# TensorEngine's wait for the last chunk of gathered rows in each group, rewritten without run-time branches

A Trainium2 kernel in raw Bass, reviewed for correctness before it was run.

## The reference

~~~python
import numpy as np
import jax
import jax.numpy as jnp
def _softmax(x, axis=-1):
    return jax.nn.softmax(x, axis=axis)
def _gelu(x):
    return jax.nn.gelu(x, approximate=True)
def _silu(x):
    return jax.nn.silu(x)
def _sigmoid(x):
    return jax.nn.sigmoid(x)
def _layernorm(x, axis=-1, eps=1e-05):
    m = jnp.mean(x, axis=axis, keepdims=True)
    v = jnp.var(x, axis=axis, keepdims=True)
    return (x - m) / jnp.sqrt(v + eps)
def _scatter_add(tgt, idx, src, axis=0):
    return tgt.at[idx].add(src)
def _segment_sum(src, seg, n):
    return jax.ops.segment_sum(src, seg, n)
kernel_name = 'mk_gnn_ffn_d1_gnn_r8_6d8924'
def setup_inputs(seed: int=0):
    np.random.seed(seed)
    _w = jnp.asarray
    def _rec_inputs():
        import jax
        import jax.numpy as jnp
        _gk = jax.random.key(seed)
        x = -0.0003713 + 1 * jax.random.normal(jax.random.fold_in(_gk, 1), (6250, 256), jnp.float32)
        src = jax.random.randint(jax.random.fold_in(_gk, 2), (200000,), 0, 6250, jnp.int32)
        dst = jax.random.randint(jax.random.fold_in(_gk, 3), (200000,), 0, 6250, jnp.int32)
        _o = jnp.argsort(dst, stable=True)
        src = src[_o]
        dst = dst[_o]
        edge_type_8 = jax.random.randint(jax.random.fold_in(_gk, 12), (200000,), 0, 8, jnp.int32)
        return (x, src, dst, edge_type_8)
    x, src, dst, edge_type_8 = _rec_inputs()
    def _L0_gnn_setup():
        import jax, jax.numpy as jnp
        import numpy as np
        N, E, D, R, L = (6250, 31250, 256, 8, 3)
        key = jax.random.key(seed)
        k = jax.random.split(key, 7)
        scale = 1.0 / np.sqrt(D)
        x = jax.random.normal(k[0], (N, D), dtype=jnp.float32)
        edge_index = jax.random.randint(k[1], (2, E), 0, N, dtype=jnp.int64)
        edge_type = jax.random.randint(k[2], (E,), 0, R, dtype=jnp.int64)
        W_rel = jax.random.normal(k[3], (L, R, D, D), dtype=jnp.float32) * scale
        W_root = jax.random.normal(k[4], (L, D, D), dtype=jnp.float32) * scale
        bias = jax.random.normal(k[5], (L, D), dtype=jnp.float32) * 0.02
        return {'x': x, 'edge_index': edge_index, 'edge_type': edge_type, 'W_rel': W_rel, 'W_root': W_root, 'bias': bias}
    _L0_gnn_all = _L0_gnn_setup()
    _L0_gnn_in = {k: v for k, v in _L0_gnn_all.items() if k in ('W_rel', 'W_root', 'bias')}
    del _L0_gnn_all
    def _L0_ffn_setup():
        import jax, jax.numpy as jnp
        import numpy as np
        EPS = 1e-08
        key = jax.random.key(seed)
        kx, kw, kb = jax.random.split(key, 3)
        B, S, K, N = (64, 512, 256, 256)
        x = jax.random.normal(kx, (B, S, K), dtype=jnp.float32)
        bound_w = np.sqrt(6.0 / K) / np.sqrt(1.0 + 5.0)
        weight = jax.random.uniform(kw, (N, K), dtype=jnp.float32, minval=-bound_w, maxval=bound_w)
        bound_b = 1.0 / np.sqrt(K)
        bias = jax.random.uniform(kb, (N,), dtype=jnp.float32, minval=-bound_b, maxval=bound_b)
        return {'x': x, 'weight': weight, 'bias': bias}
    _L0_ffn_all = _L0_ffn_setup()
    _L0_ffn_in = {k: v for k, v in _L0_ffn_all.items() if k in ('weight', 'bias')}
    del _L0_ffn_all
    return {'x': x, 'src': src, 'dst': dst, 'edge_type_8': edge_type_8, 'L0_gnn_W_rel': _L0_gnn_in['W_rel'], 'L0_gnn_W_root': _L0_gnn_in['W_root'], 'L0_gnn_bias': _L0_gnn_in['bias'], 'L0_ffn_weight': _L0_ffn_in['weight'], 'L0_ffn_bias': _L0_ffn_in['bias']}
def reference(x, src, dst, edge_type_8, L0_gnn_W_rel, L0_gnn_W_root, L0_gnn_bias, L0_ffn_weight, L0_ffn_bias):
    import jax
    import jax.numpy as jnp
    def _L0_gnn_ref(x, edge_index, edge_type, W_rel, W_root, bias):
        import jax, jax.numpy as jnp
        import numpy as np
        N, E, D, R, L = (6250, 31250, 256, 8, 3)
        src, dst = (edge_index[0], edge_index[1])
        n_layers = W_rel.shape[0]
        for l in range(n_layers):
            xr = jnp.einsum('nd,rde->rne', x, W_rel[l])
            msg = xr[edge_type, src]
            agg = jax.ops.segment_sum(msg, dst, num_segments=x.shape[0])
            x = jax.nn.relu(agg + x @ W_root[l] + bias[l])
        return x
    def _L0_ffn_ref(x, weight, bias):
        import jax, jax.numpy as jnp
        import numpy as np
        EPS = 1e-08
        orig_shape = x.shape
        K = weight.shape[1]
        xf = x.reshape(-1, K)
        log_x = jnp.log(jnp.abs(xf) + EPS)
        x_sign = jnp.sign(xf)
        log_w = jnp.log(jnp.abs(weight) + EPS)
        w_sign = jnp.sign(weight)
        mx = jnp.max(log_x, axis=-1, keepdims=True)
        mw = jnp.max(log_w, axis=-1, keepdims=True)
        acc = jnp.einsum('mk,nk->mn', jnp.exp(log_x - mx), jnp.exp(log_w - mw))
        log_out = jnp.log(acc) + mx + mw.T
        out_sign = jnp.sign(jnp.einsum('mk,nk->mn', x_sign, w_sign))
        out = out_sign * jnp.exp(log_out) + bias
        return out.reshape(orig_shape[:-1] + (weight.shape[0],))
    edge_index = jnp.stack([src, dst])
    x = x + _L0_gnn_ref(_layernorm(x, axis=-1), edge_index, edge_type_8, L0_gnn_W_rel, L0_gnn_W_root, L0_gnn_bias)
    x = x + _L0_ffn_ref(_layernorm(x, axis=-1)[None], L0_ffn_weight, L0_ffn_bias)[0]
    return x
_drawn_inputs = setup_inputs
def setup_inputs(seed=0):
    import zlib
    import numpy as np
    out = dict(_drawn_inputs(seed))
    spreads = {}
    factors = {'L0_gnn_bias': 8.0, 'L0_ffn_bias': 200.0}
    for name, (base, spread) in spreads.items():
        noise = np.random.default_rng([zlib.crc32(name.encode()), seed]).standard_normal(out[name].shape)
        drawn = base * np.exp(spread * noise) if base else spread * noise
        out[name] = jnp.asarray(drawn.astype(out[name].dtype))
    for name, factor in factors.items():
        out[name] = (out[name] * factor).astype(out[name].dtype)
    return out
~~~

## The kernel before

This version passed the check below.

Parts that the change does not touch are left out, as marked.

~~~python
from contextlib import ExitStack
import concourse.bass as bass
from concourse import mybir
N, D, E, R, L = 6250, 256, 200000, 8, 3
P = 128
KH = D // P
TILES = -(-N // P)
LAST_ROWS = N - (TILES - 1) * P
NP_ = TILES * P
CH = 3
TE = CH * P
TPG = 9
GROUPS = -(-E // (TE * TPG))
TRIPLES = GROUPS * TPG
CHUNKS = TRIPLES * CH
WIN = 16
SLOTS = P + WIN
BLOCKS = -(-TRIPLES // P)
FULL_BLOCKS = TRIPLES // P
LAST_TRIPLES = TRIPLES - FULL_BLOCKS * P
FULL_TRIPLES = E // TE
TAIL = E - FULL_TRIPLES * TE
BATCH = 3
BATCHES = TPG // BATCH
AHEAD = TPG
NO_TYPE = 1 << 17
META = 13
XC = 6
XCHUNKS = 8
FETCHED = GROUPS // 2 - 1
HALF = P // 2
LOADS = 32
QUARTERS = P // LOADS
SLOW_FETCHED = (GROUPS - 2) // QUARTERS
LN_EPS = 1e-5
LOG_EPS = 1e-8
assert TRIPLES == FULL_TRIPLES + 2 and 0 < TAIL < TE and BLOCKS == FULL_BLOCKS + 1 and TILES == XC * XCHUNKS + 1
assert WIN * R == P and GROUPS > TILES and GROUPS == 2 * FETCHED + 2 and GROUPS == QUARTERS * SLOW_FETCHED + 2
def gnn_ffn(nc, x, src, dst, etype, w_rel, w_root, gnn_bias, ffn_w, ffn_b, out):
    fp32, bf16 = mybir.dt.float32, mybir.dt.bfloat16
    i32, u32 = mybir.dt.int32, mybir.dt.uint32
    ALU = mybir.AluOpType
    ACT = mybir.ActivationFunctionType
    AX = mybir.AxisListType.X
    DVE, PE, SCALAR = mybir.EngineType.DVE, mybir.EngineType.PE, mybir.EngineType.Activation
    SP = mybir.EngineType.SP
    ds = bass.ds
    tables = [nc.dram_tensor(f"node_table{i}", [NP_, D], fp32, kind="Internal").ap() for i in range(2)]
    span_dram = nc.dram_tensor("triple_span", [2, BLOCKS * P], fp32, kind="Internal").ap()
    meta_dram = nc.dram_tensor("group_meta", [GROUPS, META], i32, kind="Internal").ap()
    place_dram = nc.dram_tensor("group_place", [GROUPS, 3], fp32, kind="Internal").ap()
    end_dram = nc.dram_tensor("tile_end", [TILES, 1], i32, kind="Internal").ap()
    ctx = ExitStack()
    with ctx:
        def sb(name, shape, dt):
            return ctx.enter_context(nc.sbuf_tensor(name, shape, dt))
        def at(name, shape, dt, base, offset=0):
            return nc.alloc_sbuf_tensor_at(name, shape, dt, offset=base + offset)
        def sem(name):
            return ctx.enter_context(nc.semaphore(name))
# ... lines 61 to 140 left out
        diag = sb("diag", [P, KH, P], fp32)
        slow_rows = at("slow_rows", [LOADS, 2 * QUARTERS, D // 2], fp32, slow_at)
        assert QUARTERS * D * 4 <= KH * (D * 6 + P * 4)
        ones = sb("ones", [P, P], fp32)
        banks = [ctx.enter_context(nc.psum_tensor(f"bank{i}", [P, 512], fp32)) for i in range(8)]
# ... lines 146 to 204 left out
        far_fetched = [[sem(f"far_fetched{l}_{h}") for h in range(2)] for l in range(L)]
        far_copied = sem("far_copied")
        slow_fetched = [sem(f"slow_fetched{l}") for l in range(L)]
        slow_copied = sem("slow_copied")
        last_gathered = sem("last_gathered")
        gathered = [sem(f"gathered{k}") for k in range(TPG)]
        onehot_ready = sem("onehot_ready")
# ... lines 212 to 235 left out
        dve_mark, act_mark = sem("dve_mark"), sem("act_mark")
        sp_mark, pe_mark = sem("sp_mark"), sem("pe_mark")
        x_res_loaded = sem("x_res_loaded")
        x1_ready = sem("x1_ready")
# ... lines 240 to 245 left out
        sgnT_ready = sem("sgnT_ready")
        lns_ready = sem("lns_ready")
        osgn_ready = sem("osgn_ready")
        out_done = sem("out_done")
        out_stored = sem("out_stored")
        x_chunks = [(c * XC, (c + 1) * XC) for c in range(XCHUNKS - 1)] + [((XCHUNKS - 1) * XC, TILES)]
        x_full = x[0:(TILES - 1) * P, :].rearrange("(t p) d -> p t d", p=P)
        FULL_EDGES = FULL_BLOCKS * P * TE
        REST = FULL_TRIPLES - FULL_BLOCKS * P
        block = ctx.enter_context(nc.Block())
        @block.sync
        def _(sp):
            def load_weights(l):
                for h in range(KH):
                    sp.dma_start(wrel[:, h, :].rearrange("p (r e) -> p r e", r=R),
                                 w_rel[ds(l, 1), :, h * P:(h + 1) * P, :].rearrange("o r p e -> (o p) r e")).then_inc(rel_loaded, 16)
            for c, (lo, hi) in enumerate(x_chunks):
                end = min(hi, TILES - 1)
                sp.dma_start(x_in[:, lo:end, :], x_full[:, lo:end, :]).then_inc(x_loaded[c], 16)
            sp.wait_ge(x_padded, 1)
            sp.dma_start(x_in[0:LAST_ROWS, TILES - 1, :], x[(TILES - 1) * P:N, :]).then_inc(x_loaded[-1], 16)
            sp.wait_ge(edges_padded, 2)
            for to, of in ((dst_raw, dst), (type_raw, etype)):
                sp.dma_start(to[:, 0:FULL_BLOCKS, :], of[0:FULL_EDGES].rearrange("(b p e) -> p b e", p=P, e=TE)).then_inc(edges_loaded, 16)
                sp.dma_start(to[0:REST, FULL_BLOCKS, :], of[FULL_EDGES:FULL_TRIPLES * TE].rearrange("(p e) -> p e", e=TE)).then_inc(edges_loaded, 16)
                sp.dma_start(to[REST:REST + 1, FULL_BLOCKS, 0:TAIL], of[FULL_TRIPLES * TE:E].unsqueeze(0)).then_inc(edges_loaded, 16)
            sp.dma_start(dst_raw[REST:REST + 1, FULL_BLOCKS, TAIL:TE], dst[E - (TE - TAIL):E].unsqueeze(0)).then_inc(edges_loaded, 16)
            sp.dma_start(dst_raw[REST + 1:REST + 2, FULL_BLOCKS, :], dst[E - TE:E].unsqueeze(0)).then_inc(edges_loaded, 16)
            sp.dma_start(w_raw[:, :, :], ffn_w.rearrange("(h p) k -> p h k", p=P)).then_inc(ffn_loaded, 16)
            sp.dma_start(bias_bc[:, :, :], gnn_bias.unsqueeze(0).to_broadcast([P, L, D])).then_inc(biases_loaded, 16)
            sp.dma_start(fbias_bc[:, :], ffn_b.unsqueeze(0).to_broadcast([P, D])).then_inc(biases_loaded, 16)
            for c, (lo, hi) in enumerate(x_chunks):
                sp.wait_ge(xn_ready, hi)
                sp.dma_start(tables[0][lo * P:hi * P, :].rearrange("(t p) d -> p t d", p=P), x_in[:, lo:hi, :]).then_inc(first_stored, 16)
            sp.wait_ge(span_taken, 1)
            sp.dma_start(span_dram.rearrange("m (b p) -> (m b) p", p=P), span_rows[:, :]).then_inc(span_stored, 16)
            sp.wait_ge(span_stored, 16)
            for m in range(2):
                sp.dma_start(span9[:, m, :], span_dram[m, 0:TRIPLES].rearrange("(g k) -> g k", k=TPG)).then_inc(span_loaded, 16)
            sp.wait_ge(turned, 11)
            load_weights(0)
            full_groups = src[0:(GROUPS - 2) * TPG * TE].rearrange("(g e) -> g e", e=TPG * TE)
            sp.dma_start(far_idx[0:1, :].rearrange("o (g e) -> o g e", e=P),
                         full_groups[1::2, TPG * TE - P:TPG * TE].unsqueeze(0)).then_inc(far_idx_loaded, 16)
            groups_too = src[0:(GROUPS - 1) * TPG * TE].rearrange("(g e) -> g e", e=TPG * TE)
            sp.dma_start(far_idx[1:2, 0:SLOW_FETCHED * P].rearrange("o (g e) -> o g e", e=P),
                         groups_too[QUARTERS::QUARTERS, TPG * TE - P:TPG * TE].unsqueeze(0)).then_inc(far_idx_loaded, 16)
            for l in range(L):
                sp.dma_start(wroot[:, l, :, :], w_root[ds(l, 1), :, :].rearrange("o (h p) e -> (o p) h e", p=P)).then_inc(root_loaded, 16)
            sp.wait_ge(meta_ready, 1)
            sp.dma_start(meta_dram, g_meta[:, :]).then_inc(meta_stored, 16)
            sp.dma_start(place_dram, g_place[:, :]).then_inc(meta_stored, 16)
            sp.wait_ge(meta_stored, 16 * 2)
            sp.dma_start(meta_row[:, :], meta_dram.rearrange("g m -> (g m)").unsqueeze(0)).then_inc(meta_loaded, 16)
            sp.dma_start(place_bc[:, :, :], place_dram.unsqueeze(0).to_broadcast([P, GROUPS, 3])).then_inc(place_loaded, 16)
            sp.wait_ge(ends_ready, 1)
            sp.dma_start(end_dram, tile_i[:, :]).then_inc(ends_stored, 16)
            sp.wait_ge(ends_stored, 16)
            sp.dma_start(end_row[0:1, 1:TILES + 1], end_dram.rearrange("t o -> (t o)").unsqueeze(0)).then_inc(ends_loaded, 16)
            sp.wait_ge(first_stored, 16 * XCHUNKS)
            def fetch(layer):
                sp.wait_ge(far_idx_loaded, 32)
                with sp.Fori(0, FETCHED) as i:
                    sp.wait_ge(far_copied, i * 2 + (layer * 2 * FETCHED + 2))
                    sp.sem_inc(sp_mark, 1)
                    for q in range(P // LOADS):
                        _, nodes = nc.values_load_multi_w_load_instructions(
                            far_idx[0:1, ds(i * P + q * LOADS, LOADS)], engines=[SP], min_val=0, max_val=N - 1,
                            skip_runtime_bounds_check_because="sources are nodes")
                        for m in range(LOADS):
                            p = q * LOADS + m
                            sp.dma_start(far_rows[p:p + 1, :].rearrange("o (a b) -> o a b", a=2),
                                         tables[layer % 2][ds(nodes[m], 1), :].rearrange("o (a b) -> o a b", a=2)
                                         ).then_inc(far_fetched[layer][p // HALF], 16)
            fetch(0)
            for layer in range(L - 1):
                sp.wait_ge(out_ready, (layer + 1) * GROUPS + 1)
                sp.wait_ge(stored, 16 * TILES * (layer + 1) + 16)
                load_weights(layer + 1)
                fetch(layer + 1)
            sp.wait_ge(out_stored, 16 * TILES + 16)
        @block.gpsimd
        def _(pool):
            count = [0]
            def step(ins):
                count[0] += 1
                ins.then_inc(setup, 1)
                pool.wait_ge(setup, count[0])
            def iota_to(to, of, pattern, base, by_partition):
                step(pool.iota(of, pattern=pattern, base=base, channel_multiplier=by_partition))
                step(pool.tensor_copy(to, of))
            pool.memset(src_raw[:, FULL_BLOCKS, :], 0).then_inc(src_padded, 1)
            pool.memset(dst_raw[:, FULL_BLOCKS, :], 0).then_inc(edges_padded, 1)
            pool.memset(type_raw[:, FULL_BLOCKS, :], NO_TYPE).then_inc(edges_padded, 1)
            step(pool.memset(ident[:, :], 1.0))
            step(pool.affine_select(ident[:, :], ident[:, :], pattern=[[1, P]], compare_op=ALU.is_equal,
                                    fill=0.0, base=0, channel_multiplier=-1))
            pool.tensor_copy(ident_bf[:, :], ident[:, :]).then_inc(ident_ready, 1)
            pool.wait_ge(src_loaded, 16 * 5)
            pool.tensor_copy(src_f, src_raw[:, :, :]).then_inc(src_ready, 1)
            iota_to(tile_code[:, :], iota_i[:, :], [[P * R, TILES], [1, R]], 0, 0)
            iota_to(node_code[:, :], iota_i[:, 0:P], [[R, P]], 0, 0)
            iota_to(own_place[:, :], iota_i[:, 0:1], [[0, 1]], 0, 1)
            iota_to(tile_f[:, 0:1], iota_i[0:TILES, 0:1], [[0, 1]], P, P)
            iota_to(tile_f[:, 1:2], iota_i[0:TILES, 0:1], [[0, 1]], 1, 1)
            iota_to(g_f[:, 0:1], iota_i[0:GROUPS, 0:1], [[0, 1]], 0, 1)
            iota_to(by_tile[:, :], iota_i[0:TILES, 0:GROUPS], [[1, GROUPS]], 1, 0)
            step(pool.iota(iota_i[:, 0:P], pattern=[[1, P]], base=0, channel_multiplier=0))
            pool.sem_inc(iota_ready, 1)
            pool.wait_ge(idx_ready, 1)
            for layer in range(L):
                if layer == 0:
                    pool.wait_ge(first_stored, 16 * XCHUNKS)
                else:
                    pool.wait_ge(stored, 16 * TILES * layer + 16)
                for g in range(GROUPS):
                    for k in range(TPG if g < GROUPS - 1 else TPG - 1):
                        n = layer * TRIPLES + g * TPG + k
                        if n >= TPG:
                            pool.wait_ge(seg_ready, n - TPG + 1)
                        fetched = g % 2 or (layer and g and g % QUARTERS == 0)
                        for j in range(CH - 1 if fetched and k == TPG - 1 else CH):
                            s = (k * CH + j) * D
                            pool.indirect_dma_start(
                                rows[:, s:s + D], None, tables[layer % 2],
                                bass.IndirectOffsetOnAxis(ap=idx[:, g * TPG + k, j:j + 1], axis=0),
                            ).then_inc(last_gathered if k * CH + j == TPG * CH - 1 else gathered[k], 16)
        @block.tensor
        def _(pe):
            pe.sem_inc(xT_ps_ready, 1)
            pe.sem_inc(out_ready, 1)
            extras = pe.alloc_register("pe_extras")
            pe.reg_mov(extras, 0)
            owed = pe.alloc_register("pe_owed")
            pe.reg_mov(owed, 0)
            def products(to, of, hot, k=0, hot_k=0):
                for h in range(KH):
                    for j in range(CH):
                        s = (k * CH + j) * D + h * P
                        last = nc.tensor.matmul(to[:, h, :], of[:, s:s + P], hot[:, hot_k * CH + j, :], start=(j == 0), stop=(j == CH - 1))
                return last
            def last_rows(layer, g):
                k = TPG - 1
                copied = layer * 2 * FETCHED
                pe.wait_ge(gathered[k], (g + layer * (GROUPS - 1)) * (16 * (CH - 1)) + 16 * (CH - 1))
                with pe.If(g % 2 > 0):
                    pe.wait_ge(far_copied, g + (copied + 3))
                    pe.sem_inc(pe_mark, 1)
                with pe.Else():
                    if layer == 0:
                        pe.wait_ge(last_gathered, g * 8 + 16)
                    else:
                        before = 16 * (GROUPS // 2) + (layer - 1) * 16 * (SLOW_FETCHED + 1)
                        with pe.If(g % QUARTERS > 0):
                            pe.wait_ge(last_gathered, g * 4 + (before + 24))
                            pe.sem_inc(pe_mark, 1)
                        with pe.Else():
                            pe.wait_ge(last_gathered, before + 16)
                            pe.wait_ge(slow_copied, g + ((layer - 1) * QUARTERS * SLOW_FETCHED + QUARTERS))
                            pe.sem_inc(pe_mark, 1)
                    pe.sem_inc(pe_mark, 1)
            def rows_of(layer, g, k):
                gg = g + layer * GROUPS
                if k < TPG - 1:
                    pe.wait_ge(gathered[k], gg * (16 * CH) + 16 * CH)
                else:
                    with pe.If(g < GROUPS - 1):
                        last_rows(layer, g)
                        pe.sem_inc(pe_mark, 1)
            def extra_products(layer, g, more):
                with pe.If(more > 0):
                    transform(layer, g + layer * GROUPS)
                    pe.reg_mov(owed, 0)
                    for k in range(TPG):
                        rows_of(layer, g, k)
                    pe.wait_ge(rel_loaded, 32 * (layer + 1))
                    pe.sem_inc(rows_landed, 1)
                    with pe.Fori(0, more):
                        with pe.Fori(0, TPG):
                            with pe.Fori(0, R) as r:
                                done = pe.snap(extras, min_val=0, max_val=1 << 20)
                                pe.wait_ge(onehot_x_ready, done + 1)
                                pe.sem_inc(pe_mark, 1)
                                products(extra_ps, rows_x, onehot_x).then_inc(seg_x_ready, 1)
                                pe.wait_ge(sums_x_ready, done + 1)
                                pe.sem_inc(pe_mark, 1)
                                for h in range(KH):
                                    last = nc.tensor.matmul(extra_out, sums_x[:, h, :], wrel[:, h, ds(r * D, D)],
                                                            start=(h == 0), stop=(h == KH - 1))
                                last.then_inc(out_x_ready, 1)
                                pe.reg_add(extras, extras, 1)
                    pe.sem_inc(pe_mark, 1)
            def turn(gg):
                pe.wait_ge(x_tile_loaded, gg * 16 + 16)
                pe.wait_ge(root_used, gg + 1)
                pe.sem_inc(pe_mark, 1)
                for h in range(KH):
                    last = nc.tensor.transpose(xT_ps[:, h, :], x_tile[:, h * P:(h + 1) * P], ident[:, :])
                last.then_inc(xT_ps_ready, 1)
            def transform(layer, count):
                with pe.If(pe.snap(owed, min_val=0, max_val=1) > 0):
                    pe.wait_ge(rel_loaded, 32 * (layer + 1))
                    pe.wait_ge(agg_ready, count + 1)
                    pe.wait_ge(group_done, count + 1)
                    pe.sem_inc(pe_mark, 1)
                    def multiply(half):
                        for r in range(R):
                            for h in range(KH):
                                last = nc.tensor.matmul(out_ps, agg[:, half * KH + h, r, 0:P], wrel[:, h, r * D:(r + 1) * D],
                                                        start=(r == 0 and h == 0), stop=(r == R - 1 and h == KH - 1))
                        last.then_inc(out_ready, 1)
                    if isinstance(count, int):
                        multiply((count + 1) % 2)
                    else:
                        with pe.If(count % 2 > 0):
                            multiply(0)
                        with pe.Else():
                            multiply(1)
                        pe.sem_inc(pe_mark, 1)
            def group(layer, g, late=None):
                gg = g + layer * GROUPS
                _, (more,) = nc.values_load_multi_w_load_instructions(
                    meta_row[0:1, ds(g * META + (TPG + 2), 1)], engines=[PE], min_val=0, max_val=TILES,
                    skip_runtime_bounds_check_because="a count of tiles")
                extra_products(layer, g, more)
                for k in range(TPG):
                    n = g * TPG + (layer * TRIPLES + k)
                    if k % BATCH == 0:
                        pe.wait_ge(onehot_ready, gg * BATCHES + (k // BATCH + 1))
                    if k == TPG - 1:
                        with pe.If(g < GROUPS - 1):
                            last_rows(layer, g)
                            pe.wait_ge(agg_added, n + 1)
                            pe.sem_inc(pe_mark, 1)
                            products(seg[k % 3], rows, onehot[:, k // BATCH, :, :], k, k % BATCH).then_inc(seg_ready, 1)
                        with pe.Else():
                            pe.wait_ge(agg_added, n + 3)
                            pe.sem_inc(seg_ready, 1)
                        pe.sem_inc(pe_mark, 1)
                        continue
                    rows_of(layer, g, k)
                    pe.wait_ge(agg_added, n + 1)
                    pe.sem_inc(pe_mark, 1)
                    products(seg[k % 3], rows, onehot[:, k // BATCH, :, :], k, k % BATCH).then_inc(seg_ready, 1)
                    if k == 1:
                        transform(layer, gg)
                        pe.reg_mov(owed, 1)
                    if late and k == BATCH:
                        with pe.If(g < late[0]):
                            turn_ended(layer, late[1])
                    if late and k == BATCH + 2:
                        with pe.If(g < late[0]):
                            multiply_ended(layer, late[1])
                    if layer == 0 and k == BATCH:
                        turn(gg)
                    if layer == 0 and k == BATCH + 2:
                        pe.wait_ge(root_loaded, 16 * L)
                        pe.wait_ge(xT_ready, gg + 1)
                        pe.sem_inc(pe_mark, 1)
                        for h in range(KH):
                            last = nc.tensor.matmul(root_ps, xT[:, h, :], wroot[:, 0, h, :], start=(h == 0), stop=(h == KH - 1))
                        last.then_inc(root_ready, 1)
            pe.wait_ge(ident_ready, 1)
            def turn_edges(of, first_bank):
                for j in range(CH):
                    for b in range(FULL_BLOCKS):
                        last = nc.tensor.transpose(banks[first_bank + j][:, b * P:(b + 1) * P], of[:, b, j * P:(j + 1) * P], ident[:, :])
                    last.then_inc(turned, 1)
            def turn_last(of, bank, first):
                for j in range(CH):
                    c = first + j * LAST_TRIPLES
                    last = nc.tensor.transpose(banks[bank][:, c:c + LAST_TRIPLES], of[0:LAST_TRIPLES, FULL_BLOCKS, j * P:(j + 1) * P],
                                               ident[0:LAST_TRIPLES, 0:LAST_TRIPLES])
                return last
            pe.wait_ge(src_ready, 1)
            turn_edges(src_f, 0)
            turn_last(src_f, 3, 0).then_inc(turned, 1)
            pe.wait_ge(idx_ready, 1)
            pe.wait_ge(span_ready, 1)
            nc.tensor.transpose(banks[3][0:2 * BLOCKS, 0:P], span[:, :, :].rearrange("p m b -> p (m b)"), ident[:, :]).then_inc(span_turned, 1)
            pe.wait_ge(code_ready, 1)
            turn_edges(code_f[:, :, :], 4)
            pe.wait_ge(idx_taken, CH)
            pe.wait_ge(key_ready, 1)
            turn_edges(key_f, 0)
            turn_last(code_f[:, :, :], 7, 0)
            turn_last(key_f, 7, CH * LAST_TRIPLES).then_inc(turned, 1)
            pe.wait_ge(keys_taken, 2)
            pe.wait_ge(span_taken, 1)
            pe.wait_ge(w_ready, 1)
            for m in range(KH):
                for kh in range(KH):
                    nc.tensor.transpose(banks[m][:, kh * P:(kh + 1) * P], w_raw[:, m, kh * P:(kh + 1) * P], ident[:, :])
                    nc.tensor.transpose(banks[2 + m][:, :].bitcast(bf16)[:, kh * P:(kh + 1) * P],
                                        w_sgn[:, m, kh * P:(kh + 1) * P], ident_bf[:, :])
                last = nc.tensor.matmul(banks[7][:, m * P:(m + 1) * P], ones[:, :], diag[:, m, :], start=True, stop=True)
            last.then_inc(w_transposed, 1)
            pe.wait_ge(w_taken, 1)
            pe.wait_ge(meta_loaded, 16)
            pe.wait_ge(ends_loaded, 16)
            def turn_ended(layer, t):
                if layer < L - 1:
                    done = t + layer * TILES
                    pe.wait_ge(fin_ready, done + 1)
                    pe.wait_ge(acc_set, done + 1)
                    pe.sem_inc(pe_mark, 1)
                    for h in range(KH):
                        last = nc.tensor.transpose(nextT_ps[:, h, :], new_x[:, h * P:(h + 1) * P], ident[:, :])
# ... lines 554 to 556 left out
                pe.wait_ge(mag_ready, t + 1)
                pe.sem_inc(pe_mark, 1)
                for h in range(KH):
                    nc.tensor.transpose(sgn_ps[:, h, :], sgn[:, h * P:(h + 1) * P], ident_bf[:, :])
# ... lines 561 to 563 left out
            def multiply_ended(layer, t):
                if layer < L - 1:
                    pe.wait_ge(nextT_ready, t + (layer * TILES + 1))
                    pe.sem_inc(pe_mark, 1)
                    nc.tensor.matmul(next_ps, one_row[:, :], bias_bc[0:1, layer + 1, :], start=True, stop=False)
                    for h in range(KH):
# ... lines 570 to 573 left out
                pe.wait_ge(magT_ready, t + 1)
                pe.sem_inc(pe_mark, 1)
                for h in range(KH):
                    nc.tensor.matmul(lns_ps, magT[:, h, :], wT[:, h, :], start=(h == 0), stop=(h == KH - 1))
# ... lines 578 to 580 left out
            for layer in range(L):
# ... lines 582 to 584 left out
                with pe.Fori(1, TILES) as t:
                    _, (start, end) = nc.values_load_multi_w_load_instructions(
                        end_row[0:1, ds(t, 2)], engines=[PE], min_val=0, max_val=GROUPS)
                    with pe.If(end > start):
                        with pe.Fori(start, end) as g:
                            group(layer, g, (start + 1, t - 1))
                    with pe.Else():
                        transform(layer, end + layer * GROUPS)
                        pe.reg_mov(owed, 0)
                        turn_ended(layer, t - 1)
                        multiply_ended(layer, t - 1)
                    pe.sem_inc(pe_mark, 1)
                transform(layer, (layer + 1) * GROUPS)
                pe.reg_mov(owed, 0)
# ... lines 599 to 601 left out
        def _(act):
# ... lines 603 to 644 left out
            def group(layer, g, late=None):
# ... lines 646 to 650 left out
                if late:
                    with act.If(g < late[0]):
                        ended(layer, late[1])
                if layer == 0:
# ... lines 655 to 659 left out
                if late and layer < L - 1:
                    with act.If(g < late[0]):
                        next_sums(layer, late[1])
                if layer:
                    with act.If(g < GROUPS - 2):
                        fetch(layer, g)
            def fetch(layer, g):
                act.wait_ge(slow_copied, g + ((layer - 1) * QUARTERS * SLOW_FETCHED + 1))
                act.sem_inc(act_mark, 1)
                _, nodes = nc.values_load_multi_w_load_instructions(
                    far_idx[1:2, ds(g * LOADS, LOADS)], engines=[SCALAR], min_val=0, max_val=N - 1,
                    skip_runtime_bounds_check_because="sources are nodes")
                for m in range(LOADS):
                    act.dma_start(slow_rows[m:m + 1, ds(g % QUARTERS * 2, 2), :],
                                  tables[layer % 2][ds(nodes[m], 1), :].rearrange("o (a b) -> o a b", a=2)
                                  ).then_inc(slow_fetched[layer], 16)
# ... lines 676 to 680 left out
            def ended(layer, t, last=False):
# ... lines 682 to 690 left out
                if not last:
                    with act.If(t < TILES - 2):
                        row = nc.s_assert_within(t * P + P, P, (TILES - 2) * P, skip_runtime_bounds_check_because="the branch is taken where a full tile follows")
                        act.dma_start(xres[:, :], x[ds(row, P), :]).then_inc(x_res_loaded, 16)
                    with act.Else():
                        act.dma_start(xres[0:LAST_ROWS, :], x[(TILES - 1) * P:N, :]).then_inc(x_res_loaded, 16)
                act.wait_ge(z_ready, t + 1)
# ... lines 698 to 708 left out
                if last:
                    act.dma_start(out[(TILES - 1) * P:N, :], res[0:LAST_ROWS, :]).then_inc(out_stored, 16)
                else:
                    row = nc.s_assert_within(t * P, 0, (TILES - 2) * P, skip_runtime_bounds_check_because="the last tile comes behind the loop")
                    act.dma_start(out[ds(row, P), :], res[:, :]).then_inc(out_stored, 16)
# ... lines 714 to 722 left out
            for layer in range(L):
# ... lines 724 to 730 left out
                with act.Fori(1, TILES) as t:
                    _, (start, end) = nc.values_load_multi_w_load_instructions(
                        end_row[0:1, ds(t, 2)], engines=[SCALAR], min_val=0, max_val=GROUPS)
                    with act.If(end > start):
                        with act.Fori(start, end) as g:
                            group(layer, g, (start + 1, t - 1))
                    with act.Else():
                        ended(layer, t - 1)
                        if layer < L - 1:
# ... lines 740 to 749 left out
        def _(dve):
# ... lines 751 to 766 left out
            dve.sem_inc(agg_ready, 1)
            dve.sem_inc(far_copied, 2)
            dve.sem_inc(slow_copied, QUARTERS)
            def statistics(c):
                lo, hi = x_chunks[c]
                dve.wait_ge(x_loaded[c], 32 if c == XCHUNKS - 1 else 16)
                for t in range(lo, hi):
                    last = nc.vector.bn_stats(stats[:, t - lo, :], x_in[:, t, :])
# ... lines 775 to 872 left out
            def extra_tiles(layer, g, first, more):
                gg = g + layer * GROUPS
                with dve.If(more > 0):
                    groups = dve.snap(spread, min_val=0, max_val=1 << 20)
                    dve.wait_ge(rows_landed, groups + 1)
# ... lines 878 to 903 left out
            def take_fetched(layer, g):
# ... lines 905 to 907 left out
                s = (TPG * CH - 1) * D
                nc.vector.tensor_copy(rows[:, s:s + D], far_rows[:, :]).then_inc(far_copied, 2)
            def take_slow(layer, g):
                dve.wait_ge(slow_fetched[layer], g * (16 * P // QUARTERS))
                held(g)
                s = (TPG * CH - 1) * D
                for q in range(QUARTERS):
                    last = nc.vector.tensor_copy(rows[q * LOADS:(q + 1) * LOADS, s:s + D], slow_rows[:, 2 * q:2 * q + 2, :].rearrange("p a b -> p (a b)"))
                last.then_inc(slow_copied, QUARTERS)
            def group(layer, g, late=None):
                gg = g + layer * GROUPS
                if layer < L - 1 and g % 2 and g < GROUPS - 1:
                    take_fetched(layer, g)
                if layer == 1 and g and g % QUARTERS == 0:
                    take_slow(layer, g)
                if layer == L - 1:
                    with dve.If(g < GROUPS - 1):
                        with dve.If(g % 2 > 0):
                            take_fetched(layer, g)
                        with dve.Else():
                            with dve.If(g > 0):
                                with dve.If(g % QUARTERS < 1):
                                    take_slow(layer, g)
                                dve.sem_inc(dve_mark, 1)
# ... lines 932 to 945 left out
                for k in range(TPG):
# ... lines 947 to 958 left out
                    elif layer < L - 1:
                        (add if g < GROUPS - 1 else no_edge)()
                    else:
                        with dve.If(g < GROUPS - 1):
                            add()
                        with dve.Else():
                            no_edge()
                        dve.sem_inc(dve_mark, 1)
                    if k % BATCH == BATCH - 1 and not (k == TPG - 1 and last_group):
                        make_onehots(g + 1, k // BATCH).then_inc(onehot_ready, 1)
                    if late and k < BATCH:
                        with dve.If(g < late[0]):
                            if k == 0:
                                dve.wait_ge(group_done, late[0] + (layer * GROUPS + 1))
                            (normalise, magnitudes, scaled)[k](late[1])
                    if late and k == TPG - 1:
                        with dve.If(g < late[0]):
                            result(late[1])
                dve.wait_ge(agg_added, g * TPG + (layer * TRIPLES + TPG + 3))
# ... lines 978 to 1045 left out
            with dve.Fori(1, TILES) as t:
                _, (start, end) = nc.values_load_multi_w_load_instructions(
                    end_row[0:1, ds(t, 2)], engines=[DVE], min_val=0, max_val=GROUPS)
                with dve.If(end > start):
                    with dve.Fori(start, end) as g:
                        group(L - 1, g, (start + 1, t - 1))
                with dve.Else():
                    dve.wait_ge(group_done, end + ((L - 1) * GROUPS + 2))
                    dve.sem_inc(dve_mark, 1)
# ... lines 1055 to 1058 left out
_INS = ["x", "src", "dst", "edge_type_8", "L0_gnn_W_rel", "L0_gnn_W_root", "L0_gnn_bias", "L0_ffn_weight", "L0_ffn_bias"]
_OUTS = [((N, D), "float32")]
def kernel(**inputs):
# ... lines 1062 to 1067 left out
    for name in _INS:
        a = _np.ascontiguousarray(inputs[name])
        arrays[f"in_{name}_dram"] = a
        args.append(nc.dram_tensor(f"in_{name}_dram", a.shape, _mybir.dt.from_np(a.dtype), kind="ExternalInput").ap())
    for i, (shape, dtype) in enumerate(_OUTS):
        dt = _mybir.dt.from_np(_np.dtype(dtype))
        args.append(nc.dram_tensor(f"out_{i}_dram", shape, dt, kind="ExternalOutput").ap())
# ... lines 1075 to 1079 left out
~~~

## The change

The last 128 rows of a group reach `rows` by one of three routes: an indirect gather from GpSimd, a copy of `far_rows`, or, from layer 1 on, a copy of `slow_rows`. The old `last_rows` chose the matching semaphore with nested run-time `pe.If` blocks on the parity and the quarter of `g`. The new version waits on all the semaphores with thresholds linear in `g`. Each threshold requires a new increment only in groups that use that route and is already met in the others, so TensorEngine drops the branches from its inner path.

~~~diff
--- before.py
+++ after.py
@@ -387,24 +387,16 @@
             def last_rows(layer, g):
                 k = TPG - 1
                 copied = layer * 2 * FETCHED
                 pe.wait_ge(gathered[k], (g + layer * (GROUPS - 1)) * (16 * (CH - 1)) + 16 * (CH - 1))
-                with pe.If(g % 2 > 0):
-                    pe.wait_ge(far_copied, g + (copied + 3))
-                    pe.sem_inc(pe_mark, 1)
-                with pe.Else():
-                    if layer == 0:
-                        pe.wait_ge(last_gathered, g * 8 + 16)
-                    else:
-                        before = 16 * (GROUPS // 2) + (layer - 1) * 16 * (SLOW_FETCHED + 1)
-                        with pe.If(g % QUARTERS > 0):
-                            pe.wait_ge(last_gathered, g * 4 + (before + 24))
-                            pe.sem_inc(pe_mark, 1)
-                        with pe.Else():
-                            pe.wait_ge(last_gathered, before + 16)
-                            pe.wait_ge(slow_copied, g + ((layer - 1) * QUARTERS * SLOW_FETCHED + QUARTERS))
-                            pe.sem_inc(pe_mark, 1)
-                    pe.sem_inc(pe_mark, 1)
+                pe.wait_ge(far_copied, g + (copied + 2))
+                if layer == 0:
+                    pe.wait_ge(last_gathered, g * 8 + 8)
+                else:
+                    before = 16 * (GROUPS // 2) + (layer - 1) * 16 * (SLOW_FETCHED + 1)
+                    pe.wait_ge(last_gathered, g * 4 + (before + 12))
+                    pe.wait_ge(slow_copied, g + ((layer - 1) * QUARTERS * SLOW_FETCHED + 1))
+                pe.sem_inc(pe_mark, 1)
             def rows_of(layer, g, k):
                 gg = g + layer * GROUPS
                 if k < TPG - 1:
                     pe.wait_ge(gathered[k], gg * (16 * CH) + 16 * CH)
~~~

## The check

The check is the build for the chip, then a run in the instruction-level simulator with its race detector on. The run must end, and the outputs must be finite and agree with the reference within bounds. The ways it can end:

A. it passes
B. a data race: two accesses to the same memory (SBUF, PSUM or DRAM) that nothing orders, a PSUM bank conflict among them
C. a semaphore race: a wait that different increments can meet, or an increment or clear that is not ordered with a wait and can change what the wait sees
D. deadlock or hang: instructions wait on each other for ever, whether the build finds the cycle, the simulator stops, or the run times out
E. NaN or inf turns up in an output or on the way
F. wrong values: finite, but they differ from the reference by more than the check allows
G. a read of memory that was never written or still holds another tile's data, or an access out of bounds
H. the build refuses the kernel: no space, an operand or instruction that the hardware rules do not allow, or a check of the builder such as low-precision accumulation
I. the chip stops the program with an error

## The review, before the run

The constants are GROUPS=58, TPG=9, CH=3, FETCHED=28, QUARTERS=4 and SLOW_FETCHED=14. Only TensorEngine's waits in front of the last chunk of `rows` change. The writers, the slot reuse through `seg_ready`, the PSUM banks and the matmuls are untouched. `last_rows` still runs only under `g < GROUPS - 1`, so g is 0 to 56.

**far_copied.** VectorEngine starts it at 2 and adds 2 for each odd g from 1 to 55, which is 56 a layer.
- For odd g the count, less `copied`, is g+1 before the copy and g+3 after it. The wait `g + (copied + 2)` therefore needs this group's copy.
- For even g the count is already g+2. At g=56 it is 58 against 58, and layer 1 at g=0 asks 58 and finds 58.
- No group passes early and none hangs.

**slow_copied.** It starts at 4 and gains 4 at g=4, 8, ..., 56 in layers 1 and 2.
- At g=4 the wait is 5, while the count is 4 before the copy and 8 after it.
- At g=5, 6 and 7 the waits are 6, 7 and 8 against 8. At g=56 the wait is 57, with the count going from 56 to 60.
- Layer 2 starts at 60 and asks 57 at g=0 and 61 at g=4.
- ACT's `fetch` already uses the same in-between threshold on this semaphore, and that version passed. A wait inside an engine's step is therefore accepted.

**last_gathered, layer 0.** The DMA adds 16 for each even g.
- At odd g, `g * 8 + 8` is exactly the total of the earlier gathers: 16 at g=1, 448 at g=55.
- At even g it is 16·(g/2)+8, halfway into this group's own gather.

**last_gathered, layers 1 and 2.** `before` is 464, then 704. Gathers happen at g=0, 2, 6, ..., 54, which is 15 a layer.
- Relative to `before`, the waits for g=0 to 6 are 12, 16, 20, 24, 28, 32 and 36. The completed totals are 16, 16, 32, 32, 32, 32 and 48.
- At g=53 the wait is 224 against 224. At g=54 it is 228, with the count going from 224 to 240. At g=56 it is 236 against 240.
- No wait exceeds what has been issued, so there is no deadlock. Each gathering group needs its own DMA to have begun counting.

**Least trusted place.** This is the pair `pe.wait_ge(last_gathered, g * 8 + 8)` and `g * 4 + (before + 12)`. The Trainium skill, "DMA: Bandwidth & Descriptors", says that up to 16 DMA engines each post +1 and that only the full 16 proves the data has landed. Thresholds 8, 12 or 4 counts into a gather can let the matmul read `rows` too early on silicon. The old thresholds, `g * 8 + 16` and `g * 4 + (before + 24)`, were whole multiples of 16.

The separate `gathered[k]` wait does not close this gap, because the gather for j=2 increments `last_gathered` alone. Whether the check reports it depends on how the simulator applies a completion. If +16 is one event at the end of the DMA, threshold 20 can be met only by the step from 16 to 32, and the order is complete. If the detector models 16 unit increments, it would report a data race or an ambiguous wait.

**Overlap on one semaphore.** The next last-chunk gather is issued only after `pool.wait_ge(seg_ready, n - TPG + 1)`, behind TensorEngine's use of the previous one. With whole increments, two such DMAs never share the count in flight.

**Extra tiles.** `rows_of` calls the same `last_rows` at the same g. VectorEngine's copy stands ahead of the extra work, as before, so repeating the waits is harmless.

**Build.** There are up to four register-valued waits in a row, closed by `pe.sem_inc(pe_mark, 1)`. The old code already ran three such waits together, for `onehot_ready`, `gathered[k]` and `agg_added`. Fewer branches and `%` expressions remain. No visible line waits on `pe_mark`.

**Numerics and bounds.** Operands, shapes and arithmetic are unchanged.

With whole-step completions every threshold works out. The partial DMA threshold is a real hardware hazard, and it is the one suspicion that no line of the code closes.

Chances: A 52%, B 25%, C 15%, D 3%, E 1%, F 1%, G 1%, H 1%, I 1%.

Forecast: A

## The result

The version failed with a semaphore race.

~~~text
SemaphoreRace: PE (I-18702) waits for semaphore $165 last_gathered >= 8, which can be met part-way through Pool (I-3067) (incremented it to 16): on hardware the wait may pass before all of it has landed.
~~~

## The repair

A later version passed the same check. Against the failing version:

~~~diff
--- before.py
+++ after.py
@@ -384,22 +384,22 @@
                         s = (k * CH + j) * D + h * P
                         last = nc.tensor.matmul(to[:, h, :], of[:, s:s + P], hot[:, hot_k * CH + j, :], start=(j == 0), stop=(j == CH - 1))
                 return last
             def last_rows(layer, g):
                 k = TPG - 1
                 copied = layer * 2 * FETCHED
                 pe.wait_ge(gathered[k], (g + layer * (GROUPS - 1)) * (16 * (CH - 1)) + 16 * (CH - 1))
                 pe.wait_ge(far_copied, g + (copied + 2))
                 if layer == 0:
-                    pe.wait_ge(last_gathered, g * 8 + 8)
+                    pe.wait_ge(last_gathered, g // 2 * 16 + 16)
                 else:
                     before = 16 * (GROUPS // 2) + (layer - 1) * 16 * (SLOW_FETCHED + 1)
-                    pe.wait_ge(last_gathered, g * 4 + (before + 12))
+                    pe.wait_ge(last_gathered, (g + 2) // QUARTERS * 16 + (before + 16))
                     pe.wait_ge(slow_copied, g + ((layer - 1) * QUARTERS * SLOW_FETCHED + 1))
                 pe.sem_inc(pe_mark, 1)
             def rows_of(layer, g, k):
                 gg = g + layer * GROUPS
                 if k < TPG - 1:
                     pe.wait_ge(gathered[k], gg * (16 * CH) + 16 * CH)
                 else:
                     with pe.If(g < GROUPS - 1):
                         last_rows(layer, g)
~~~

## Why

The two lines at fault are `pe.wait_ge(last_gathered, g * 8 + 8)` and `pe.wait_ge(last_gathered, g * 4 + (before + 12))`. In the printed lines the semaphore `last_gathered` is raised only by the indirect gather from GpSimd, with `.then_inc(last_gathered if k * CH + j == TPG * CH - 1 else gathered[k], 16)`. That is a DMA increment of 16, which can arrive in parts.

The message quotes a threshold of 8 against an increment to 16. Only layer 0 with g = 0 gives 8, because 0 * 8 + 8 = 8 and layers 1 and 2 start from `before` = 464 and 704. The gather of the first group's last chunk takes the semaphore from 0 to 16. The wait can be met when it reaches 8, with the rest of the transfer still under way. The matmuls in `products(...)` for k = 8 may then read part of `rows` before it is written.

The same arithmetic holds further on.

- In layer 0, every even g asks for 16·(g/2) + 8, halfway through its own gather. Every odd g asks for a multiple of 16, so up to g = 54 the `last_gathered` wait that closes a gather comes one group after the matmuls that read it; for g = 56 no later `last_gathered` wait of layer 0 closes it.
- In layers 1 and 2 both values of `before` are multiples of 16. The wait is 12 counts into the gather at g = 0 and 4 counts into it at g = 2, 6, ..., 54.
- Groups 3 and 4 ask for 24 and 28 above `before`. They are still partway through the gather of group 2, which ends at 32. Only group 5 asks for 32.

The removed branches had avoided this. `g * 8 + 16` was used only for even g, and `g * 4 + (before + 24)` only for g = 2, 6, ..., 54, where both are multiples of 16. A line with a slope of 8 or 4 per group cannot stay on multiples of 16 for every g.

The repair replaces both thresholds with steps.

- `g // 2 * 16 + 16` gives 16, 16, 32, 32, ..., 464 for g = 0, 1, 2, 3, ..., 56. That is the full total of the gathers issued up to g, and 464 is the layer's total of 29 gathers.
- `(g + 2) // QUARTERS * 16 + (before + 16)` gives, above `before`, 16 for g = 0 and 1, 32 for g = 2 to 5 and 48 for g = 6. It ends at 240 for g = 54 and 56, the total of 15 gathers.

Every wait on `last_gathered` is now the end value of a gather, and none asks for more than the gathers up to that group add. This cures the fault: the matmuls wait for the whole transfer that they read.

The waits on `far_copied` and `slow_copied` have nothing to do with the message. At some g they stay between two values in the repaired version: for odd g the `far_copied` wait is g + 2 above `copied`, while one copy moves the count from g + 1 to g + 3. Each of those steps belongs to one VectorEngine instruction, and the check passed with them.

Two things stay open. The tool reported only the layer 0 wait, and no run shows the layer 1 and 2 line failing alone; the arithmetic there is of the same kind. The message also does not show whether the wait belongs to `group` or to the extra products, since both call `last_rows`.

## On a chip

Yes, it could do harm: the Trainium skill, "DMA: Bandwidth & Descriptors", says that each of the 16 DMA engines posts its own +1 and that only the full 16 shows that all data has landed. A wait for 8 may therefore let TensorEngine multiply stale or unwritten rows, which would give wrong sums without an error. No chip run is shown.

## The review in hindsight

The review named the exact pair of lines, worked out that they stop "8, 12 or 4 counts into a gather", and still forecast A, with 15% on C.

The review set out both models of a completion, and its sentence "If +16 is one event at the end of the DMA, threshold 20 can be met only by the step from 16 to 32, and the order is complete." is right as a condition. What went wrong is the weight: the forecast favoured the one-event model, although that model contradicts the rule quoted just before it, that only the full 16 proves the data has landed.

The passing precedent, ACT's `fetch` with its in-between threshold, concerns `slow_copied`. A VectorEngine instruction raises that semaphore, so the precedent says nothing of a DMA; the review rightly claimed it only for "an engine's step".

The code itself pointed the other way. The visible DMA waits use whole multiples of 16, such as `gg * (16 * CH) + 16 * CH`, and the removed branches kept `last_gathered` on such multiples. The review ended by saying that no line closes this suspicion, which should have moved the forecast to C.

## What to carry to other kernels

When branches around waits are folded into one formula, evaluate the formula for every trip and ask whether each value is the end of an increment. For a semaphore raised by a DMA, each threshold that waits for a transfer must be the full count after a transfer, a multiple of 16 here, and no lower than the count after the transfer whose data is read next; floor division can make steps where a straight line would land in between. That is needed but does not suffice: check also that no later transfer on the same semaphore can be in flight before the counted ones have landed, since its early increments could fill the count. A threshold between two values passed this check on a semaphore that one engine instruction raises by 2 or 4, and that does not carry over to a DMA.
